# First raw-Bass version of the DLRM tower: gather, pairwise bilinear products in split float32r, top MLP, pipelined over eight batch blocks on five engines

A Trainium2 kernel in raw Bass, reviewed for correctness before it was run.

## The reference

~~~python
import numpy as np
import jax
import jax.numpy as jnp
def _softmax(x, axis=-1):
    return jax.nn.softmax(x, axis=axis)
def _gelu(x):
    return jax.nn.gelu(x, approximate=True)
def _silu(x):
    return jax.nn.silu(x)
def _sigmoid(x):
    return jax.nn.sigmoid(x)
def _layernorm(x, axis=-1, eps=1e-05):
    m = jnp.mean(x, axis=axis, keepdims=True)
    v = jnp.var(x, axis=axis, keepdims=True)
    return (x - m) / jnp.sqrt(v + eps)
def _scatter_add(tgt, idx, src, axis=0):
    return tgt.at[idx].add(src)
def _segment_sum(src, seg, n):
    return jax.ops.segment_sum(src, seg, n)
kernel_name = 'mk_dlrm_tower_d1_rec_r8_a50d77'
def setup_inputs(seed: int=0):
    np.random.seed(seed)
    _w = jnp.asarray
    def _rec_inputs():
        import jax
        import jax.numpy as jnp
        _tk = jax.random.key(seed)
        dense_ctx = jax.random.normal(jax.random.fold_in(_tk, 190), (2048, 16), jnp.float32)
        ids = jnp.stack([jax.random.randint(jax.random.fold_in(_tk, 200 + f), (2048,), 0, v, jnp.int32) for f, v in enumerate([125000, 12500, 1250, 12500, 1000, 125000, 12500, 1000, 1000, 1250, 1250, 125000, 1250, 12500, 1000, 1250, 1000, 12500, 1250, 12500, 1000, 12500, 12500, 1250, 1000, 1250, 1000, 1250, 1000, 1000, 1000, 1000])], axis=1)
        tbl_0 = 0.05 * jax.random.normal(jax.random.fold_in(_tk, 500 + 0), (125000, 64), jnp.float32)
        tbl_1 = 0.05 * jax.random.normal(jax.random.fold_in(_tk, 500 + 1), (12500, 64), jnp.float32)
        tbl_2 = 0.05 * jax.random.normal(jax.random.fold_in(_tk, 500 + 2), (1250, 64), jnp.float32)
        tbl_3 = 0.05 * jax.random.normal(jax.random.fold_in(_tk, 500 + 3), (12500, 64), jnp.float32)
        tbl_4 = 0.05 * jax.random.normal(jax.random.fold_in(_tk, 500 + 4), (1000, 64), jnp.float32)
        tbl_5 = 0.05 * jax.random.normal(jax.random.fold_in(_tk, 500 + 5), (125000, 64), jnp.float32)
        tbl_6 = 0.05 * jax.random.normal(jax.random.fold_in(_tk, 500 + 6), (12500, 64), jnp.float32)
        tbl_7 = 0.05 * jax.random.normal(jax.random.fold_in(_tk, 500 + 7), (1000, 64), jnp.float32)
        tbl_8 = 0.05 * jax.random.normal(jax.random.fold_in(_tk, 500 + 8), (1000, 64), jnp.float32)
        tbl_9 = 0.05 * jax.random.normal(jax.random.fold_in(_tk, 500 + 9), (1250, 64), jnp.float32)
        tbl_10 = 0.05 * jax.random.normal(jax.random.fold_in(_tk, 500 + 10), (1250, 64), jnp.float32)
        tbl_11 = 0.05 * jax.random.normal(jax.random.fold_in(_tk, 500 + 11), (125000, 64), jnp.float32)
        tbl_12 = 0.05 * jax.random.normal(jax.random.fold_in(_tk, 500 + 12), (1250, 64), jnp.float32)
        tbl_13 = 0.05 * jax.random.normal(jax.random.fold_in(_tk, 500 + 13), (12500, 64), jnp.float32)
        tbl_14 = 0.05 * jax.random.normal(jax.random.fold_in(_tk, 500 + 14), (1000, 64), jnp.float32)
        tbl_15 = 0.05 * jax.random.normal(jax.random.fold_in(_tk, 500 + 15), (1250, 64), jnp.float32)
        tbl_16 = 0.05 * jax.random.normal(jax.random.fold_in(_tk, 500 + 16), (1000, 64), jnp.float32)
        tbl_17 = 0.05 * jax.random.normal(jax.random.fold_in(_tk, 500 + 17), (12500, 64), jnp.float32)
        tbl_18 = 0.05 * jax.random.normal(jax.random.fold_in(_tk, 500 + 18), (1250, 64), jnp.float32)
        tbl_19 = 0.05 * jax.random.normal(jax.random.fold_in(_tk, 500 + 19), (12500, 64), jnp.float32)
        tbl_20 = 0.05 * jax.random.normal(jax.random.fold_in(_tk, 500 + 20), (1000, 64), jnp.float32)
        tbl_21 = 0.05 * jax.random.normal(jax.random.fold_in(_tk, 500 + 21), (12500, 64), jnp.float32)
        tbl_22 = 0.05 * jax.random.normal(jax.random.fold_in(_tk, 500 + 22), (12500, 64), jnp.float32)
        tbl_23 = 0.05 * jax.random.normal(jax.random.fold_in(_tk, 500 + 23), (1250, 64), jnp.float32)
        tbl_24 = 0.05 * jax.random.normal(jax.random.fold_in(_tk, 500 + 24), (1000, 64), jnp.float32)
        tbl_25 = 0.05 * jax.random.normal(jax.random.fold_in(_tk, 500 + 25), (1250, 64), jnp.float32)
        tbl_26 = 0.05 * jax.random.normal(jax.random.fold_in(_tk, 500 + 26), (1000, 64), jnp.float32)
        tbl_27 = 0.05 * jax.random.normal(jax.random.fold_in(_tk, 500 + 27), (1250, 64), jnp.float32)
        tbl_28 = 0.05 * jax.random.normal(jax.random.fold_in(_tk, 500 + 28), (1000, 64), jnp.float32)
        tbl_29 = 0.05 * jax.random.normal(jax.random.fold_in(_tk, 500 + 29), (1000, 64), jnp.float32)
        tbl_30 = 0.05 * jax.random.normal(jax.random.fold_in(_tk, 500 + 30), (1000, 64), jnp.float32)
        tbl_31 = 0.05 * jax.random.normal(jax.random.fold_in(_tk, 500 + 31), (1000, 64), jnp.float32)
        _rk = jax.random.fold_in(_tk, 7)
        W_top1 = 0.0441942 * jax.random.normal(jax.random.fold_in(_tk, 801), (512, 512), jnp.float32)
        W_top2 = 0.0441942 * jax.random.normal(jax.random.fold_in(_tk, 802), (512, 256), jnp.float32)
        W_top3 = 0.0625 * jax.random.normal(jax.random.fold_in(_tk, 803), (256, 1), jnp.float32)
        b_top1 = jnp.zeros((512,), jnp.float32)
        b_top2 = jnp.zeros((256,), jnp.float32)
        return (dense_ctx, ids, tbl_0, tbl_1, tbl_2, tbl_3, tbl_4, tbl_5, tbl_6, tbl_7, tbl_8, tbl_9, tbl_10, tbl_11, tbl_12, tbl_13, tbl_14, tbl_15, tbl_16, tbl_17, tbl_18, tbl_19, tbl_20, tbl_21, tbl_22, tbl_23, tbl_24, tbl_25, tbl_26, tbl_27, tbl_28, tbl_29, tbl_30, tbl_31, W_top1, b_top1, W_top2, b_top2, W_top3)
    dense_ctx, ids, tbl_0, tbl_1, tbl_2, tbl_3, tbl_4, tbl_5, tbl_6, tbl_7, tbl_8, tbl_9, tbl_10, tbl_11, tbl_12, tbl_13, tbl_14, tbl_15, tbl_16, tbl_17, tbl_18, tbl_19, tbl_20, tbl_21, tbl_22, tbl_23, tbl_24, tbl_25, tbl_26, tbl_27, tbl_28, tbl_29, tbl_30, tbl_31, W_top1, b_top1, W_top2, b_top2, W_top3 = _rec_inputs()
    def _L0_rec_setup():
        import jax, jax.numpy as jnp
        import numpy as np
        key = jax.random.key(seed)
        k1, k2 = jax.random.split(key)
        B, F, D = (512, 32, 64)
        P = F * (F - 1) // 2
        x = jax.random.normal(k1, (B, F, D), dtype=jnp.float32)
        W = jax.random.normal(k2, (P, D, D), dtype=jnp.float32) * (1.0 / np.sqrt(D))
        return {'x': x, 'W': W}
    _L0_rec_all = _L0_rec_setup()
    _L0_rec_in = {k: v for k, v in _L0_rec_all.items() if k in ('W',)}
    del _L0_rec_all
    return {'dense_ctx': dense_ctx, 'ids': ids, 'tbl_0': tbl_0, 'tbl_1': tbl_1, 'tbl_2': tbl_2, 'tbl_3': tbl_3, 'tbl_4': tbl_4, 'tbl_5': tbl_5, 'tbl_6': tbl_6, 'tbl_7': tbl_7, 'tbl_8': tbl_8, 'tbl_9': tbl_9, 'tbl_10': tbl_10, 'tbl_11': tbl_11, 'tbl_12': tbl_12, 'tbl_13': tbl_13, 'tbl_14': tbl_14, 'tbl_15': tbl_15, 'tbl_16': tbl_16, 'tbl_17': tbl_17, 'tbl_18': tbl_18, 'tbl_19': tbl_19, 'tbl_20': tbl_20, 'tbl_21': tbl_21, 'tbl_22': tbl_22, 'tbl_23': tbl_23, 'tbl_24': tbl_24, 'tbl_25': tbl_25, 'tbl_26': tbl_26, 'tbl_27': tbl_27, 'tbl_28': tbl_28, 'tbl_29': tbl_29, 'tbl_30': tbl_30, 'tbl_31': tbl_31, 'W_top1': W_top1, 'b_top1': b_top1, 'W_top2': W_top2, 'b_top2': b_top2, 'W_top3': W_top3, 'L0_rec_W': _L0_rec_in['W']}
def reference(dense_ctx, ids, tbl_0, tbl_1, tbl_2, tbl_3, tbl_4, tbl_5, tbl_6, tbl_7, tbl_8, tbl_9, tbl_10, tbl_11, tbl_12, tbl_13, tbl_14, tbl_15, tbl_16, tbl_17, tbl_18, tbl_19, tbl_20, tbl_21, tbl_22, tbl_23, tbl_24, tbl_25, tbl_26, tbl_27, tbl_28, tbl_29, tbl_30, tbl_31, W_top1, b_top1, W_top2, b_top2, W_top3, L0_rec_W):
    import jax
    import jax.numpy as jnp
    def _L0_rec_ref(x, W):
        import jax, jax.numpy as jnp
        import numpy as np
        F = x.shape[1]
        idx_i, idx_j = np.triu_indices(F, k=1)
        xi = x[:, idx_i, :]
        xj = x[:, idx_j, :]
        left = jnp.einsum('bpd,pde->bpe', xi, W)
        out = jnp.sum(left * xj, axis=-1)
        return out
    e = jnp.stack([tbl_0[ids[:, 0]], tbl_1[ids[:, 1]], tbl_2[ids[:, 2]], tbl_3[ids[:, 3]], tbl_4[ids[:, 4]], tbl_5[ids[:, 5]], tbl_6[ids[:, 6]], tbl_7[ids[:, 7]], tbl_8[ids[:, 8]], tbl_9[ids[:, 9]], tbl_10[ids[:, 10]], tbl_11[ids[:, 11]], tbl_12[ids[:, 12]], tbl_13[ids[:, 13]], tbl_14[ids[:, 14]], tbl_15[ids[:, 15]], tbl_16[ids[:, 16]], tbl_17[ids[:, 17]], tbl_18[ids[:, 18]], tbl_19[ids[:, 19]], tbl_20[ids[:, 20]], tbl_21[ids[:, 21]], tbl_22[ids[:, 22]], tbl_23[ids[:, 23]], tbl_24[ids[:, 24]], tbl_25[ids[:, 25]], tbl_26[ids[:, 26]], tbl_27[ids[:, 27]], tbl_28[ids[:, 28]], tbl_29[ids[:, 29]], tbl_30[ids[:, 30]], tbl_31[ids[:, 31]]], axis=1)
    z = _L0_rec_ref(e, L0_rec_W)
    z = z.reshape(z.shape[0], -1)
    h = jnp.concatenate([z, dense_ctx], axis=1)
    h = jnp.maximum(h @ W_top1 + b_top1, 0.0)
    h = jnp.maximum(h @ W_top2 + b_top2, 0.0)
    y = h @ W_top3
    return y
_drawn_inputs = setup_inputs
def setup_inputs(seed=0):
    import zlib
    import numpy as np
    out = dict(_drawn_inputs(seed))
    spreads = {'b_top1': (0.0, 0.1), 'b_top2': (0.0, 0.1)}
    factors = {}
    for name, (base, spread) in spreads.items():
        noise = np.random.default_rng([zlib.crc32(name.encode()), seed]).standard_normal(out[name].shape)
        drawn = base * np.exp(spread * noise) if base else spread * noise
        out[name] = jnp.asarray(drawn.astype(out[name].dtype))
    for name, factor in factors.items():
        out[name] = (out[name] * factor).astype(out[name].dtype)
    return out
~~~

## The kernel

A first version; none has passed the check yet.

The kernel keeps all 256 pair-weight tiles in SBUF as float32r high and low halves. For each block of 256 samples it gathers the embeddings, transposes them feature-pair by feature-pair, and computes the bilinear products as two float32r matmuls per tile at near-fp32 accuracy. A selector matmul reduces the products into `z_sum`, and the three MLP layers of the previous block are interleaved into the current one. Placement tables (`TURN_AT`, `HIGH_AT`, `LOW_AT`, `SPLIT_AT`) start the next block's first pairs before the current block ends, and counting semaphores order every hand-off.

~~~python
from contextlib import ExitStack
import numpy as np
import concourse.bass as bass
from concourse import mybir
F32 = mybir.dt.float32
F32R = mybir.dt.float32r
U32 = mybir.dt.uint32
ALU = mybir.AluOpType
ACT = mybir.ActivationFunctionType
P = 128
BATCH = 2048
F = 32
D = 64
NB = 256
BLOCKS = BATCH // NB
BANK = 512
SUB = NB // P
PAIRS = F // 2
DENSE = 16
H1, H2 = 512, 256
TILES = [(i, k) for i in range(F - 2, -1, -1) for k in range((i + 1) // 2, PAIRS)]
UNIT = 4
UNITS = len(TILES) // UNIT
ROUNDS = 16
CHUNKS = UNITS // ROUNDS
LSLOTS, PSLOTS = 2, 4
SSLOTS = 4
RAWS = 4
EARLY = 6
WTILES = 8
WCHUNKS = len(TILES) // WTILES
WSTAGES = 3
MLPS = H1 // P + H2 // P + 1
FIRST = {i: min(q for q, t in enumerate(TILES) if t[0] == i) // UNIT for i in range(F - 1)}
LAST = {i: max(q for q, t in enumerate(TILES) if t[0] == i) // UNIT for i in range(F - 1)}
SPLIT_AT = {}
for i in range(F - 2, -1, -1):
    had = LAST[i + SSLOTS] if i + SSLOTS <= F - 2 else LAST[i % SSLOTS] - UNITS
    SPLIT_AT[i] = max(FIRST[i] - 5, had, SPLIT_AT.get(i + 1, -UNITS))
NEED = [n * n // UNIT for n in range(PAIRS)]
START = [SPLIT_AT[min(2 * (PAIRS - 1 - n) + 1, F - 2)] for n in range(PAIRS)]
LOW_AT = [p - 1 for p in START]
HIGH_AT = [p - 2 if n < EARLY else max(p - 2, 0) for n, p in enumerate(START)]
TURN_AT = [-12, -9, -7, -5, -4, -3] + [max(p - 5, 0) for p in START[EARLY:]]
TURN_AT0 = [min(max(0, u - 3), UNITS + TURN_AT[0] - 2) for u in NEED]
HIGH_AT0 = [max(0, u - 2) for u in NEED]
SPLIT_AT0 = {i: HIGH_AT0[PAIRS - 1 - i // 2] for i in range(F - 1)}
L1_AT, L2_AT, L3_AT = 8, 13, 16
def at(places, places0, r, first, last):
    own = places0 if first else places
    order = sorted(own, reverse=True) if isinstance(own, dict) else range(len(own))
    due = [(n, 0) for n in order if own[n] == r and own[n] >= 0]
    if not last:
        due += [(n, 1) for n in order if places[n] < 0 and places[n] + UNITS == r]
    return due
def dlrm_kernel(nc, ids, tables, w_pairs, dense_t, w_top1, w_dense, b_top1, w_top2, b_top2, w_top3,
                ident_in, sel_in, out):
    ctx = ExitStack()
    with ctx:
        def sb(name, cols, dt=F32):
            return ctx.enter_context(nc.sbuf_tensor(name, [P, cols], dt))
        def ps(name, cols):
            return ctx.enter_context(nc.psum_tensor(name, [P, cols], F32))
        def sem(name):
            return ctx.enter_context(nc.semaphore(name))
        w_split = sb("w_split", len(TILES) * P, F32R)
        late = sb("late", (EARLY + H1 // P + H2 // P) * NB)
        x_main = sb("x_main", PAIRS * NB)
        raw = sb("raw", RAWS * SUB * P)
        x_high = sb("x_high", NB, F32R)
        x_low = sb("x_low", 2 * NB)
        s_high = sb("s_high", SSLOTS * NB, F32R)
        s_low = sb("s_low", SSLOTS * NB, F32R)
        prods = sb("prods", PSLOTS * UNIT * NB)
        z = sb("z", CHUNKS * NB)
        dense = sb("dense", NB)
        w1 = sb("w1", CHUNKS * H1)
        w1d = sb("w1d", H1)
        w2 = sb("w2", (H1 // P) * H2)
        w3 = sb("w3", H2 // P)
        b1 = sb("b1", H1 // P)
        b2 = sb("b2", H2 // P)
        ident = sb("ident", P)
        sel = sb("sel", 62)
        idx = sb("idx", SUB * F, U32)
        h1 = late[:, EARLY * NB:(EARLY + H1 // P) * NB]
        h2 = late[:, (EARLY + H1 // P) * NB:]
        y = h2[0:1, 0:NB]
        wcols = WTILES * P
        left = ps("left", LSLOTS * UNIT * NB)
        z_sum = ps("z_sum", 2 * BANK)
        turned = ps("turned", BANK)
        mlp = ps("mlp", BANK)
        consts_in = sem("consts_in")
        top_in = sem("top_in")
        zeroed = sem("zeroed")
        ids_in = sem("ids_in")
        dense_in = sem("dense_in")
        gathered = [sem(f"gathered{s}") for s in range(RAWS)]
        w_in = [sem(f"w_in{s}") for s in range(WSTAGES)]
        w_rounded = sem("w_rounded")
        w_ready = sem("w_ready")
        x_turned = sem("x_turned")
        x_ready = sem("x_ready")
        high_ready = sem("high_ready")
        low_ready = sem("low_ready")
        s_ready = sem("s_ready")
        left_ready = sem("left_ready")
        prods_ready = sem("prods_ready")
        prods_summed = sem("prods_summed")
        z_ready = sem("z_ready")
        mlp_out = sem("mlp_out")
        mlp_taken = sem("mlp_taken")
        y_out = sem("y_out")
        def x_at(k, parity):
            if parity and k >= PAIRS - EARLY:
                return late, (k - (PAIRS - EARLY)) * NB
            return x_main, k * NB
        def x_pair(k, parity):
            tensor, c = x_at(k, parity)
            return tensor[:, c:c + NB]
        def before(sem_count, first, count):
            return not first or sem_count + count > 0
        block = ctx.enter_context(nc.Block())
        @block.sync
        def _(sp):
            sp.dma_start(ident[:, :], ident_in).then_inc(consts_in, 16)
            sp.dma_start(sel[:, :], sel_in).then_inc(consts_in, 16)
            for c in range(WCHUNKS):
                stage = late[:, (c % WSTAGES) * wcols:(c % WSTAGES + 1) * wcols]
                if c >= WSTAGES:
                    sp.wait_ge(w_ready, c - WSTAGES + 1)
                for half in (0, D):
                    sp.dma_start(stage[half:half + D, :], w_pairs[:, c * wcols:(c + 1) * wcols])\
                        .then_inc(w_in[c % WSTAGES], 16)
            sp.dma_start(w1[:, :].rearrange("p (c n) -> p c n", c=CHUNKS),
                         w_top1.rearrange("(c p) n -> p c n", p=P)).then_inc(top_in, 16)
            sp.dma_start(w2[:, :].rearrange("p (c n) -> p c n", c=H1 // P),
                         w_top2.rearrange("(c p) n -> p c n", p=P)).then_inc(top_in, 16)
            sp.dma_start(w3[:, :], w_top3).then_inc(top_in, 16)
            sp.dma_start(b1[:, :], b_top1).then_inc(top_in, 16)
            sp.dma_start(b2[:, :], b_top2).then_inc(top_in, 16)
            sp.wait_ge(zeroed, 2)
            sp.dma_start(w1d[0:DENSE, :], w_dense).then_inc(top_in, 16)
            sp.dma_start(dense[0:DENSE, :], dense_t[:, 0:NB]).then_inc(dense_in, 16)
            with sp.Fori(1, BLOCKS) as t:
                sp.wait_ge(mlp_out, t * MLPS - MLPS + H1 // P)
                sp.dma_start(dense[0:DENSE, :], dense_t[:, bass.ds(t * NB, NB)]).then_inc(dense_in, 16)
                sp.wait_ge(mlp_taken, t * MLPS)
                sp.dma_start(out[:, bass.ds(t * NB - NB, NB)], y).then_inc(y_out, 16)
            sp.wait_ge(mlp_taken, BLOCKS * MLPS)
            sp.dma_start(out[:, (BLOCKS - 1) * NB:], y).then_inc(y_out, 16)
            sp.wait_ge(y_out, 16 * BLOCKS)
        @block.gpsimd
        def _(pool):
            def gather_block(t, first):
                if not first:
                    for s in range(RAWS):
                        pool.wait_ge(gathered[s], t * (PAIRS // RAWS * 2 * SUB * 16))
                pool.dma_start(idx[:, :], ids[0] if first else ids[bass.ds(t, 1), :, :].rearrange(
                    "a p c -> (a p) c")).then_inc(ids_in, 16)
                pool.wait_ge(ids_in, 16 if first else t * 16 + 16)
                for n in range(PAIRS):
                    if not first or n >= RAWS:
                        pool.wait_ge(x_turned, n - RAWS + 1 if first else t * PAIRS + (n - RAWS + 1))
                    pool.wait_ge(ids_in, 16)
                    for h in range(2):
                        f = 2 * (PAIRS - 1 - n) + h
                        for s in range(SUB):
                            c = ((n % RAWS) * SUB + s) * P + h * D
                            pool.indirect_dma_start(
                                raw[:, c:c + D], None, tables[f],
                                bass.IndirectOffsetOnAxis(ap=idx[:, f * SUB + s:f * SUB + s + 1], axis=0),
                            ).then_inc(gathered[n % RAWS], 16)
            gather_block(0, True)
            with pool.Fori(1, BLOCKS) as t:
                gather_block(t, False)
        @block.tensor
        def _(pe):
            def turn(t, n, ahead):
                g = (t + ahead) * PAIRS + n
                pe.wait_ge(gathered[n % RAWS], (t + ahead) * (PAIRS // RAWS * 2 * SUB * 16)
                           + (n // RAWS + 1) * 2 * SUB * 16)
                if not isinstance(g, int) or g >= 1:
                    pe.wait_ge(x_ready, g)
                for s in range(SUB):
                    c = ((n % RAWS) * SUB + s) * P
                    last = nc.tensor.transpose(turned[:, s * P:(s + 1) * P],
                                               raw[:, c:c + P], ident[:, :])
                last.then_inc(x_turned, 1)
            def multiply(t, r, first):
                if first and r % (WTILES // UNIT) == 0:
                    pe.wait_ge(w_ready, r // (WTILES // UNIT) + 1)
                if not first or r >= LSLOTS:
                    pe.wait_ge(prods_ready, t * UNITS + (r - LSLOTS + 1))
                for a in range(UNIT):
                    q = r * UNIT + a
                    i = TILES[q][0]
                    if a == 0 or i != TILES[q - 1][0]:
                        pe.wait_ge(s_ready, t * (F - 1) + (F - 1 - i))
                    o = left[:, ((r % LSLOTS) * UNIT + a) * NB:((r % LSLOTS) * UNIT + a + 1) * NB]
                    w = w_split[:, q * P:(q + 1) * P]
                    c = (i % SSLOTS) * NB
                    nc.tensor.matmul(o, w, s_high[:, c:c + NB], start=True, stop=False)
                    last = nc.tensor.matmul(o, w, s_low[:, c:c + NB], start=False, stop=True)
                last.then_inc(left_ready, 1)
            def reduce(t, r, first):
                c, s = divmod(r, ROUNDS)
                if s == 0 and (not first or c >= 2):
                    pe.wait_ge(z_ready, t * CHUNKS + (c - 1))
                pe.wait_ge(prods_ready, t * UNITS + (r + 1))
                for g in range(UNIT):
                    last = nc.tensor.matmul(z_sum[32 * g:32 * g + 32, (c % 2) * BANK:(c % 2) * BANK + NB],
                                            sel[:, 30 - 2 * s:62 - 2 * s],
                                            prods[:, ((r % PSLOTS) * UNIT + g) * NB:((r % PSLOTS) * UNIT + g + 1) * NB],
                                            start=(s == 0), stop=(s == ROUNDS - 1))
                last.then_inc(prods_summed, 1)
            def layer1(t, j, once):
                if j == 0:
                    if once:
                        pe.wait_ge(top_in, 16 * 6)
                    pe.wait_ge(z_ready, t * CHUNKS + CHUNKS)
                    pe.wait_ge(dense_in, t * 16 + 16)
                if not once or j:
                    pe.wait_ge(mlp_taken, t * MLPS + j)
                for c in range(CHUNKS):
                    nc.tensor.matmul(mlp[:, 0:NB], w1[:, c * H1 + j * P:c * H1 + (j + 1) * P],
                                     z[:, c * NB:(c + 1) * NB], start=(c == 0), stop=False)
                nc.tensor.matmul(mlp[:, 0:NB], w1d[:, j * P:(j + 1) * P], dense[:, :], start=False, stop=True)\
                    .then_inc(mlp_out, 1)
            def layer2(t, j):
                pe.wait_ge(mlp_taken, t * MLPS + (H1 // P + j))
                for c in range(H1 // P):
                    last = nc.tensor.matmul(mlp[:, 0:NB], w2[:, c * H2 + j * P:c * H2 + (j + 1) * P],
                                            h1[:, c * NB:(c + 1) * NB], start=(c == 0), stop=(c == H1 // P - 1))
                last.then_inc(mlp_out, 1)
            def layer3(t):
                pe.wait_ge(mlp_taken, t * MLPS + H1 // P + H2 // P)
                for c in range(H2 // P):
                    last = nc.tensor.matmul(mlp[0:1, 0:NB], w3[:, c:c + 1], h2[:, c * NB:(c + 1) * NB],
                                            start=(c == 0), stop=(c == H2 // P - 1))
                last.then_inc(mlp_out, 1)
            def top(t, r, once):
                if L1_AT <= r < L1_AT + H1 // P:
                    layer1(t, r - L1_AT, once)
                if L2_AT <= r < L2_AT + H2 // P:
                    layer2(t, r - L2_AT)
                if r == L3_AT:
                    layer3(t)
            def run_block(t, first=False, last=False, once=False):
                for r in range(UNITS):
                    for n, ahead in at(TURN_AT, TURN_AT0, r, first, last):
                        turn(t, n, ahead)
                    multiply(t, r, first)
                    if r % 2:
                        for d in (3, 2):
                            if r >= d:
                                reduce(t, r - d, first)
                            elif not first:
                                reduce(t - 1, r - d + UNITS, once)
                    if not first:
                        top(t - 1, r, once)
            pe.wait_ge(consts_in, 32)
            run_block(0, first=True)
            run_block(1, once=True)
            with pe.Fori(2, BLOCKS - 1) as t:
                run_block(t)
            run_block(BLOCKS - 1, last=True)
            for r in (UNITS - 2, UNITS - 1):
                reduce(BLOCKS - 1, r, False)
            for r in range(UNITS):
                top(BLOCKS - 1, r, False)
        @block.scalar
        def _(act):
            def round_w(c):
                act.wait_ge(w_in[c % WSTAGES], (c // WSTAGES + 1) * 32)
                nc.scalar.copy(w_split[:, c * wcols:(c + 1) * wcols],
                               late[:, (c % WSTAGES) * wcols:(c % WSTAGES + 1) * wcols]).then_inc(w_rounded, 1)
            def take_x(t, n, ahead, parity, first):
                k = PAIRS - 1 - n
                g = (t + ahead) * PAIRS + n
                act.wait_ge(x_turned, g + 1)
                if ahead and first:
                    act.wait_ge(w_ready, WCHUNKS)
                elif not first:
                    act.wait_ge(prods_ready, (t - 1 + ahead) * UNITS if ahead else t * UNITS)
                nc.scalar.copy(x_pair(k, (parity + ahead) % 2), turned[:, 0:NB])\
                    .then_inc(x_ready, 1)
            def high(t, n, ahead, parity):
                g = (t + ahead) * PAIRS + n
                act.wait_ge(x_ready, g + 1)
                if not isinstance(g, int) or g >= 1:
                    act.wait_ge(low_ready, g)
                nc.scalar.copy(x_high[:, :], x_pair(PAIRS - 1 - n, (parity + ahead) % 2)).then_inc(high_ready, 1)
            def split(t, i, ahead, parity, first):
                n = PAIRS - 1 - i // 2
                x = x_pair(i // 2, (parity + ahead) % 2)
                c = (i % SSLOTS) * NB
                rows = slice(D, P) if i % 2 else slice(0, D)
                if i + SSLOTS <= F - 2:
                    act.wait_ge(left_ready, (t + ahead) * UNITS + (LAST[i + SSLOTS] + 1))
                elif not (first and not ahead):
                    act.wait_ge(left_ready, (t + ahead) * UNITS + (LAST[i % SSLOTS] + 1 - UNITS))
                nc.scalar.copy(s_high[0:D, c:c + NB], x[rows, :])
                nc.scalar.copy(s_high[D:P, c:c + NB], x[rows, :])
                act.wait_ge(low_ready, (t + ahead) * PAIRS + (n + 1))
                low = x_low[rows, (n % 2) * NB:(n % 2 + 1) * NB]
                nc.scalar.copy(s_low[0:D, c:c + NB], low)
                nc.scalar.copy(s_low[D:P, c:c + NB], low).then_inc(s_ready, 1)
            def take_z(t, c, once):
                act.wait_ge(prods_summed, t * UNITS + (c + 1) * ROUNDS)
                if not once:
                    act.wait_ge(mlp_out, (t - 1) * MLPS + H1 // P)
                nc.scalar.copy(z[:, c * NB:(c + 1) * NB], z_sum[:, (c % 2) * BANK:(c % 2) * BANK + NB])\
                    .then_inc(z_ready, 1)
            def relu(t, m, once):
                act.wait_ge(mlp_out, t * MLPS + (m + 1))
                if once and m == 0:
                    act.wait_ge(w_ready, WCHUNKS)
                if m < H1 // P:
                    nc.scalar.activation(h1[:, m * NB:(m + 1) * NB], mlp[:, 0:NB], ACT.Relu, bias=b1[:, m:m + 1])\
                        .then_inc(mlp_taken, 1)
                else:
                    j = m - H1 // P
                    if not once:
                        act.wait_ge(y_out, t * 16)
                    nc.scalar.activation(h2[:, j * NB:(j + 1) * NB], mlp[:, 0:NB], ACT.Relu, bias=b2[:, j:j + 1]).then_inc(mlp_taken, 1)
            def take_y(t, once):
                act.wait_ge(mlp_out, t * MLPS + MLPS)
                nc.scalar.copy(y, mlp[0:1, 0:NB]).then_inc(mlp_taken, 1)
            def top(t, r, once):
                if L1_AT + 1 <= r < L1_AT + 1 + H1 // P:
                    relu(t, r - L1_AT - 1, once)
                if L2_AT + 1 <= r < L2_AT + 1 + H2 // P:
                    relu(t, r - L2_AT - 1 + H1 // P, once)
                if r == L3_AT + 1:
                    take_y(t, once)
            def run_block(t, parity, first=False, last=False, once=False):
                for r in range(UNITS):
                    if first:
                        for c in range(WCHUNKS):
                            if W_AT[c] == r:
                                round_w(c)
                    for n, ahead in at(TURN_AT, TURN_AT0, r, first, last):
                        take_x(t, n, ahead, parity, first)
                    highs = at(HIGH_AT, HIGH_AT0, r, first, last)
                    splits = at(SPLIT_AT, SPLIT_AT0, r, first, last)
                    for i, ahead in splits:
                        if (PAIRS - 1 - i // 2, ahead) not in highs:
                            split(t, i, ahead, parity, first)
                    for n, ahead in highs:
                        high(t, n, ahead, parity)
                        for i, far in splits:
                            if (PAIRS - 1 - i // 2, far) == (n, ahead):
                                split(t, i, far, parity, first)
                    if r == 2 and not first:
                        take_z(t - 1, CHUNKS - 1, once)
                    if r > 2 and r % ROUNDS == 2:
                        take_z(t, r // ROUNDS - 1, first)
                    if not first:
                        top(t - 1, r, once)
            run_block(0, 0, first=True)
            run_block(1, 1, once=True)
            with act.Fori(2, BLOCKS - 2, 2) as t:
                run_block(t, 0)
                run_block(t + 1, 1)
            run_block(BLOCKS - 2, 0)
            run_block(BLOCKS - 1, 1, last=True)
            take_z(BLOCKS - 1, CHUNKS - 1, False)
            for r in range(UNITS):
                top(BLOCKS - 1, r, False)
        @block.vector
        def _(dve):
            def split_w(c):
                dve.wait_ge(w_rounded, c + 1)
                cols = slice(c * wcols, (c + 1) * wcols)
                nc.vector.tensor_tensor(w_split[D:P, cols],
                                        late[D:P, (c % WSTAGES) * wcols:(c % WSTAGES + 1) * wcols],
                                        w_split[D:P, cols].bitcast(F32), ALU.subtract).then_inc(w_ready, 1)
            def low(t, n, ahead, parity, first):
                g = (t + ahead) * PAIRS + n
                dve.wait_ge(high_ready, g + 1)
                if n >= 2:
                    dve.wait_ge(s_ready, (t + ahead) * (F - 1) + 2 * (n - 2) + 1)
                elif not (first and not ahead):
                    dve.wait_ge(s_ready, (t + ahead) * (F - 1) + 2 * (n - 2))
                nc.vector.tensor_tensor(x_low[:, (n % 2) * NB:(n % 2 + 1) * NB],
                                        x_pair(PAIRS - 1 - n, (parity + ahead) % 2),
                                        x_high[:, :].bitcast(F32), ALU.subtract).then_inc(low_ready, 1)
            def products(t, r, parity, first):
                dve.wait_ge(left_ready, t * UNITS + (r + 1))
                if not first or r >= PSLOTS:
                    dve.wait_ge(prods_summed, t * UNITS + (r - PSLOTS + 1))
                a = 0
                while a < UNIT:
                    tensor, c = x_at(TILES[r * UNIT + a][1], parity)
                    b = a + 1
                    while b < UNIT:
                        tb, cb = x_at(TILES[r * UNIT + b][1], parity)
                        if tb is not tensor or cb != c + (b - a) * NB:
                            break
                        b += 1
                    o, l = (r % PSLOTS) * UNIT, (r % LSLOTS) * UNIT
                    last = nc.vector.tensor_tensor(prods[:, (o + a) * NB:(o + b) * NB],
                                                   left[:, (l + a) * NB:(l + b) * NB],
                                                   tensor[:, c:c + (b - a) * NB], ALU.mult)
                    a = b
                last.then_inc(prods_ready, 1)
            def run_block(t, parity, first=False, last=False):
                for r in range(UNITS):
                    if first:
                        for c in range(WCHUNKS):
                            if W_AT[c] == r:
                                split_w(c)
                    for n, ahead in at(LOW_AT, HIGH_AT0, r, first, last):
                        low(t, n, ahead, parity, first)
                    products(t, r, parity, first)
            nc.vector.memset(w1d[:, :], 0.0).then_inc(zeroed, 1)
            nc.vector.memset(dense[:, :], 0.0).then_inc(zeroed, 1)
            run_block(0, 0, first=True)
            with dve.Fori(1, BLOCKS - 1, 2) as t:
                run_block(t, 1)
                run_block(t + 1, 0)
            run_block(BLOCKS - 1, 1, last=True)
W_AT = [max(0, int(1.4 * c) - 2) for c in range(WCHUNKS)]
def pair_number(i, j):
    return i * (F - 1) - i * (i - 1) // 2 + (j - i - 1)
def kernel(**inputs):
    import concourse.bacc as bacc
    from concourse.bass_utils import run_bass_kernel_spmd
    w = inputs["L0_rec_W"]
    w_pairs = np.zeros((D, len(TILES), 2, D), w.dtype)
    w_top1 = np.zeros((CHUNKS * P, H1), w.dtype)
    for q, (i, k) in enumerate(TILES):
        for h in range(2):
            if 2 * k + h > i:
                p = pair_number(i, 2 * k + h)
                w_pairs[:, q, h, :] = w[p]
                c, s, g = q // (UNIT * ROUNDS), q // UNIT % ROUNDS, q % UNIT
                w_top1[c * P + 32 * g + 2 * s + h] = inputs["W_top1"][p]
    sel = np.zeros((P, 62), w.dtype)
    sel[:D, 30] = 1
    sel[D:, 31] = 1
    ids = np.ascontiguousarray(inputs["ids"].reshape(BLOCKS, SUB, P, F).transpose(0, 2, 3, 1))
    arrays = {
        "ids": ids.reshape(BLOCKS, P, F * SUB),
        "w_pairs": w_pairs.reshape(D, len(TILES) * P),
        "dense_t": np.ascontiguousarray(inputs["dense_ctx"].T),
        "w_top1": w_top1,
        "w_dense": np.ascontiguousarray(inputs["W_top1"][F * (F - 1) // 2:]),
        "b_top1": np.ascontiguousarray(inputs["b_top1"].reshape(H1 // P, P).T),
        "w_top2": np.ascontiguousarray(inputs["W_top2"]),
        "b_top2": np.ascontiguousarray(inputs["b_top2"].reshape(H2 // P, P).T),
        "w_top3": np.ascontiguousarray(inputs["W_top3"].reshape(H2 // P, P).T),
        "ident": np.eye(P, dtype=w.dtype),
        "sel": sel,
    }
    for f in range(F):
        arrays[f"tbl_{f}"] = np.ascontiguousarray(inputs[f"tbl_{f}"])
    nc = bacc.Bacc("TRN2", target_bir_lowering=False, num_devices=1)
    ap = {}
    for name, a in arrays.items():
        dt = U32 if name == "ids" else mybir.dt.from_np(a.dtype)
        ap[name] = nc.dram_tensor(f"in_{name}", a.shape, dt, kind="ExternalInput").ap()
    out = nc.dram_tensor("out_y", (1, BATCH), F32, kind="ExternalOutput").ap()
    dlrm_kernel(nc, ap["ids"], [ap[f"tbl_{f}"] for f in range(F)], ap["w_pairs"], ap["dense_t"], ap["w_top1"],
                ap["w_dense"], ap["b_top1"], ap["w_top2"], ap["b_top2"], ap["w_top3"], ap["ident"], ap["sel"], out)
    arrays["ids"] = arrays["ids"].view(np.uint32)
    result = run_bass_kernel_spmd(nc, [{f"in_{k}": v for k, v in arrays.items()}], core_ids=[0])
    return result.results[0]["out_y"].reshape(BATCH, 1)
~~~

## The check

The check is the build for the chip, then a run in the instruction-level simulator with its race detector on. The run must end, and the outputs must be finite and agree with the reference within bounds. The ways it can end:

A. it passes
B. a data race: two accesses to the same memory (SBUF, PSUM or DRAM) that nothing orders, a PSUM bank conflict among them
C. a semaphore race: a wait that different increments can meet, or an increment or clear that is not ordered with a wait and can change what the wait sees
D. deadlock or hang: instructions wait on each other for ever, whether the build finds the cycle, the simulator stops, or the run times out
E. NaN or inf turns up in an output or on the way
F. wrong values: finite, but they differ from the reference by more than the check allows
G. a read of memory that was never written or still holds another tile's data, or an access out of bounds
H. the build refuses the kernel: no space, an operand or instruction that the hardware rules do not allow, or a check of the builder such as low-precision accumulation
I. the chip stops the program with an error

## The review, before the run

**Space.** PSUM: `left` takes 4 banks, `z_sum` 2, `turned` 1 and `mlp` 1, exactly 8. SBUF: `w_split` is 128 KiB and the large buffers total 206 KiB. The small ones add about 1 KiB, so about 207 KiB of roughly 208 usable. It fits, narrowly.

**`left`.** `multiply` waits `prods_ready >= t*64 + r - 1`, so `products(r-2)` has left the slot. Each slot is two whole banks, so the DVE read and the PE write never share one. Two tiles share a bank, but each closes before the next `start=True`.

**`z_sum`.** The four groups lie in different quadrants, so their open accumulations do not clear each other's written bits. Chunk c waits `z_ready >= t*4 + c - 1`, which is `take_z` of chunk c-2. `reduce` runs two and three units late, and units 62 and 63 run in the next block's r=1. All 64 are covered.

**`turned` and `mlp`.** These alternate strictly through `x_turned`/`x_ready` and `mlp_out`/`mlp_taken`, with seven increments per block on each of the last two.

**`late`.** This holds the weight stages, then odd-block pairs, `h1` and `h2`. The 3×1024 stage columns equal its 3072. The first `take_x` into it and the first `relu` both wait `w_ready >= 32`. `y` is reused only after `y_out >= t*16`.

**`x_low`.** For n < 2, `dve.wait_ge(s_ready, (t + ahead) * (F - 1) + 2 * (n - 2))` looks too weak. The last reader of slot 0 is the split of i=2, at count T*31-2, while the wait asks only T*31-4. Slot 1 is short by two as well. However, `low` also waits `high_ready`. ACT issues `high` for the next block's n=0 and 1 at r=57, after its last split at r=55 (54 in block 0). In-order ACT execution closes this.

**`s_high`/`s_low`.** Reuse waits on `left_ready` for the slot's previous owner. With i=28 ahead, that is unit 63 of the current block.

**`x` pairs.** Pairs n ≥ 6 are single-buffered and wait `prods_ready >= t*64`. Early pairs are double-buffered and wait for block t-1. DVE's reads in `products` are ordered through ACT's split, `s_ready`, PE and `left_ready`.

**Deadlock, tight spots:**
- At r=57 ACT's `high(1)` waits for `low(0)` in DVE step 58. That needs PE unit 57, which needs only `take_x(1)` from r=55.
- At r=63 `low(3)` needs split 28, which ACT issues before `high(4)`. Split 28 needs unit 63, which needs `products(61)`.
- In the next block's r=0, splits 26 to 24 need unit 0. `high(5)` needs `low(4)`, which needs split 26, issued first.
- In block 0 at r=0, split 26 needs unit 0, which of the splits needs 30 to 28 only. At r=2, split 22 needs unit 2, which needs `products(0)`.
- Weight chunk c is ready by r ≈ 1.4c-2 and needed at r=2c. SP's refill waits on chunk c-3.

**Semaphores.** Each has one producing engine or queue. DMA waits ask for complete groups: 64 per gather slot, 32 per weight stage, 96 for `top_in`. The next group on a semaphore is issued only after the consumer has advanced. The repeated `pool.wait_ge(ids_in, 16)` is redundant.

**Indices.** `pair_number`, the selector window `30 - 2*s`, row `c*128 + 32g + 2s + h`, and the (block, partition, feature, sub) ids layout all agree. Padded tiles have zero weights. `dense` and `w1d` are zeroed before their 16-row DMAs.

**Numerics.** Both operands are split high plus low, and all four cross terms are formed. Every float32r matmul operand is written as `F32R`.

**Hardware rules.** DVE's two-SBUF-input operations start in the same quadrant, and at most one input is PSUM. Cross-half ACT copies start at partition 0 or 64. The Trainium skill's tensor-engine page allows column tiles at 0, 32, 64 and 96.

**Least trust:** build acceptance, meaning the SBUF margin, the fp32 column-tiled writes `z_sum[32 * g:32 * g + 32, ...]` at partition 96, and register-expression waits inside `Fori`. The ordering itself holds.

A 0.62, B 0.08, C 0.03, D 0.05, E 0.01, F 0.05, G 0.02, H 0.13, I 0.01.

Forecast: A

## The result

The version passed the check.

## Why

The check passed, so the build accepted the kernel, the race detector found nothing, the run ended and the outputs agreed. No run with a line left out is shown. Which line carries each ordering is therefore argued from the code.

**`x_low`, the weakest wait.** For n < 2, `low` waits `(t + ahead) * (F - 1) + 2 * (n - 2)`. With T the block that `low` prepares, slot 0 was last read by the split of i=2, the (T*31 - 2)th count of `s_ready`, while the wait asks T*31 - 4. Slot 1 was last read by the split of i=0, count T*31, and the wait asks T*31 - 2. Both are two short.

- The line `dve.wait_ge(high_ready, g + 1)` covers both. `HIGH_AT` places the next block's n=0 and 1 at r=57, and `split(0)` sits at r=55 (54 in block 0), earlier in ACT's stream.
- Slot 0 has a second cover. DVE reaches step 58 after `products(57)`. Unit 57 holds tiles 228 to 231, all of i=1, so PE has already waited for the split of i=1.
- After block 0, slot 1 has no such second path, because i=0 is first needed in unit 60. Placing `split(0)` behind `high(1)` would have exposed it (not run).

**`left`.** PE writes slot r%2 after `prods_ready` reaches t*64 + r - 1, so `products(r-2)` is done. Each slot is two banks. One less in that count would let PE write a bank that DVE is reading. Two tiles share a bank, and each runs `start=True` and then `stop=True` before the next begins. Issuing both high matmuls first would have lost a partial sum, since the second start clears the whole bank's written bits in the quadrants it writes.

**`z_sum`.** Four groups stay open in one bank through 16 rounds. This works because `z_sum[32 * g:32 * g + 32, ...]` gives each its own quadrant. Reuse of a bank waits for `take_z` of chunk c-2.

**`s_high` and `s_low`.** A split waits for the last unit of the slot's previous owner: `LAST[i + SSLOTS] + 1`, or across blocks `LAST[i % SSLOTS] + 1 - UNITS`. Without the `+ 1`, ACT could overwrite operands of a unit still running.

**`late`.** It is weight stage, then odd-block pairs, `h1` and `h2`. Block 0's `take_x` calls for the next block and the first `relu` wait `w_ready >= WCHUNKS`. For `take_x` the order also follows otherwise. The last chunk is split in DVE step 41, while PE's first turn for the next block, at r=52, follows `multiply(51)`, which waits for `products(49)`.

**No cycle.** A tight place is the start of a steady block. `high(5)` waits for `low(4)`, which waits for the split of 26. At r=0 ACT issues that split first, because its pair is not among that step's highs. Issuing `high(5)` before it would have stopped ACT and DVE on each other (not run).

**Numerics.** Rows 0 to 63 of `w_split` hold the high weights and rows 64 to 127 the low ones. `s_high` and `s_low` repeat the high and the low part of x in both halves, so two matmuls form all four cross terms.

The evidence does not show the error margin, nor which of two overlapping orderings was the one needed.

## On a chip

The pass leaves open the chip's own float32r products and, for slot 1 of `x_low`, whether ACT's read in `split(0)` is over when the later `high(1)` signals. The Trainium skill's PSUM page calls the ScalarE queue strict FIFO, which supports that order. No chip run is shown.

## The review in hindsight

The forecast was right. The deciding step was the `x_low` passage: it counted the wait as two short on both slots, did not stop there, and found the second wait in the same function, "In-order ACT execution closes this." Treating the short count alone as a race would have led to B.

Two details are loose. The review rests both slots on ACT's order, though slot 0 is also closed through PE's wait for i=1 before unit 57. It also says unit 57 "needs only `take_x(1)` from r=55". That unit further needs `products(55)` and the split of i=1 at r=51 (54 in block 0); both come earlier, so the conclusion stands.

The place it trusted least, build acceptance at about 207 KiB and column writes at partition 96, was accepted. The printed sizes supported the space count; the remaining doubt was about builder rules that the code alone does not show.

## What to carry to other kernels

In a hand-synchronised pipeline, when a wait counts short of the last reader, look for the other waits in the same function and follow the signalling engine's program order before calling it a race. Check too that the earlier access has completed, not only been issued, when that engine signals. Then note what placement that cover depends on, since moving one table entry can remove it. Where several accumulations that each use `start=True` share a PSUM bank, check that each closes before the next starts or that each has its own 32-partition quadrant.
